# A change to a kernel

A Trainium2 kernel in Tile. Each change is traced through the code before it is run; then its result is given, and at the end why.

## The inputs

From the reference program:

~~~python
kernel_name = 'mk_gnn_resnorm_d4_gnn_r8_561e7b'
~~~

The reference program's inputs, by name, type and shape:

~~~text
x: float32 [12500, 16]
src: int32 [412500]
dst: int32 [412500]
edge_attr_16: float32 [412500, 16]
edge_type_8: int32 [412500]
L0_gnn_edge_emb: float32 [8, 256]
L0_gnn_w_ih: float32 [48, 16]
L0_gnn_w_hh: float32 [48, 16]
L0_gnn_b_ih: float32 [48]
L0_gnn_b_hh: float32 [48]
L1_gnn_We: float32 [16, 256]
L1_gnn_be: float32 [256]
L1_gnn_bias: float32 [16]
L2_gnn_W1: float32 [8, 16, 16]
L2_gnn_root1: float32 [16, 16]
L2_gnn_b1: float32 [16]
L2_gnn_W2: float32 [8, 16, 16]
L2_gnn_root2: float32 [16, 16]
L2_gnn_b2: float32 [16]
L3_gnn_W1: float32 [64, 32]
L3_gnn_b1: float32 [64]
L3_gnn_W2: float32 [16, 64]
L3_gnn_b2: float32 [16]
~~~

## The kernel

This version passes the check below.

~~~python
from contextlib import ExitStack
import concourse.bass as bass
import concourse.tile as tile
from concourse import mybir
from concourse._compat import with_exitstack
from concourse.masks import make_identity
F32 = mybir.dt.float32
BF16 = mybir.dt.bfloat16
F16 = mybir.dt.float16
I32 = mybir.dt.int32
AF = mybir.ActivationFunctionType
OP = mybir.AluOpType
AX = mybir.AxisListType
PSUM = bass.MemoryType.PSUM
P = 128
D = 16
R = 8
LO = 8
NBLK = 13
NHP = NBLK * P
NPAD = NHP * LO
NH = 1564
NBANK = 4
HB = NH // NBANK
NG = NBLK * LO
CB = NHP // 4
T = 104
G = 8
LN_EPS = 1e-5
@with_exitstack
def gnn_kernel(ctx: ExitStack, tc: tile.TileContext, a: dict, out: bass.AP):
    nc = tc.nc
    nch = a["src"].shape[0] // (P * T)
    n_nodes = out.shape[0]
    const = ctx.enter_context(tc.tile_pool(name="const", bufs=1))
    state = ctx.enter_context(tc.tile_pool(name="state", bufs=1))
    dram = ctx.enter_context(tc.tile_pool(name="dram", bufs=1, space=bass.MemoryType.DRAM))
    ident = const.tile([P, P], F32, name="ident")
    make_identity(nc, ident)
    iota_h = const.tile([P, NH], F16, name="iota_h")
    iota8 = const.tile([P, LO], F32, name="iota8")
    with tc.tile_pool(name="iota", bufs=1) as work:
        iota_i = work.tile([P, NH], I32, name="iota_i")
        nc.gpsimd.iota(iota_i, pattern=[[1, NH]], base=0, channel_multiplier=0)
        nc.vector.tensor_copy(iota_h, iota_i)
        nc.vector.tensor_copy(iota8, iota_i[:, :LO])
    zeros = const.tile([P, 512], BF16, name="zeros")
    nc.vector.memset(zeros, 0.0)
    eps = const.tile([P, 1], F32, name="eps")
    nc.vector.memset(eps, LN_EPS)
    part_i = const.tile([P, 1], I32, name="part_i")
    nc.gpsimd.iota(part_i, pattern=[[0, 1]], base=0, channel_multiplier=1)
    part_lo = const.tile([P, 1], I32, name="part_lo")
    nc.vector.tensor_scalar(part_lo, part_i, 4, None, op0=OP.logical_shift_right)
    part_f = const.tile([P, 1], F32, name="part_f")
    nc.vector.tensor_copy(part_f, part_lo)
    mean_m = const.tile([P, LO, D], F32, name="mean_m")
    nc.vector.tensor_scalar(
        mean_m, iota8[:, :, None].to_broadcast([P, LO, D]), part_f, 1.0 / D, op0=OP.is_equal, op1=OP.mult
    )
    mean_m = mean_m.rearrange("p l f -> p (l f)")
    mid_ctx = ctx.enter_context(ExitStack())
    src = state.tile([P, nch * T], I32, name="src")
    dst = state.tile([P, nch * T], I32, name="dst")
    sum_t = state.tile([P, NHP], F32, name="sum_t")
    dis = state.tile([P, NG], F32, name="dis")
    x3 = state.tile([P, NG, D], F32, name="x3")
    mid = mid_ctx.enter_context(tc.tile_pool(name="mid", bufs=1))
    typ = mid.tile([P, nch * T], I32, name="typ")
    src_typ = mid.tile([P, nch * T], I32, name="src_typ")
    norm = mid.tile([P, nch * T], F32, name="norm")
    for n, (to, name) in enumerate(((src, "src"), (typ, "edge_type_8"), (dst, "dst"))):
        eng = (nc.sync, nc.scalar)[n % 2]
        eng.dma_start(
            to.rearrange("p (c t) -> p c t", t=T), a[name].rearrange("(c p t) -> p c t", p=P, t=T)
        )
    nc.vector.scalar_tensor_tensor(src_typ, src, float(R), typ, op0=OP.mult, op1=OP.add)
    def edges(arr, iv):
        return arr[:, bass.ds(iv * T, T)]
    def diagonal(name, w, cols, pool=const):
        to = pool.tile([P, LO, cols], F32, name=name, bufs=1)
        nc.vector.memset(to, 0.0)
        for l in range(LO):
            (nc.sync, nc.scalar)[l % 2].dma_start(to[l * D : (l + 1) * D, l, :], w)
        return to
    def flat(w):
        return w.rearrange("p l c -> p (l c)")
    def column(name, w, j=0):
        to = const.tile([P, 1], F32, name=name)
        nc.sync.dma_start(to, w[:, j : j + 1])
        return to
    gates_i = [flat(diagonal(f"w_ih{j}", a["w_ih_t"][:, j * D : (j + 1) * D], D)) for j in range(3)]
    gates_h = [flat(diagonal(f"w_hh{j}", a["w_hh_t"][:, j * D : (j + 1) * D], D)) for j in range(3)]
    b_ih = [column(f"b_ih{j}", a["b_ih"], j) for j in range(3)]
    b_hh = [column(f"b_hh{j}", a["b_hh"], j) for j in range(3)]
    b_rz = []
    for j in range(2):
        both = const.tile([P, 1], F32, name=f"b_rz{j}")
        nc.vector.tensor_add(both, b_ih[j], b_hh[j])
        b_rz.append(both)
    l1_bias = column("l1_bias", a["l1_bias"])
    l2_b1 = column("l2_b1", a["l2_b1"])
    l2_b2 = column("l2_b2", a["l2_b2"])
    l3_b1 = column("l3_b1", a["l3_b1"])
    root1 = flat(diagonal("root1", a["l2_root1"], D))
    root2 = flat(diagonal("root2", a["l2_root2"], D))
    with_be = const.tile([P, LO, 2 * D], F32, name="with_be")
    nc.vector.memset(with_be, 0.0)
    nc.vector.tensor_copy(with_be[:, :, :D], ident.rearrange("p (l f) -> p l f", f=D))
    for l in range(LO):
        (nc.sync, nc.scalar)[l % 2].dma_start(with_be[l * D : (l + 1) * D, l, D:], a["l1_be"])
    w1_3 = const.tile([P, 4, P], F32, name="w1_3")
    nc.vector.memset(w1_3, 0.0)
    for j in range(4):
        for s in range(2):
            for v in range(2):
                k = (s ^ v) * D
                (nc.sync, nc.scalar)[v].dma_start(
                    w1_3[32 * j + s * D : 32 * j + (s + 1) * D, j, v * 64 : (v + 1) * 64],
                    a["l3_w1_t"][k : k + D, :],
                )
    w2_3 = const.tile([P, 2 * D], F32, name="w2_3")
    nc.vector.memset(w2_3, 0.0)
    for v in range(2):
        nc.sync.dma_start(w2_3[v * 64 : (v + 1) * 64, v * D : (v + 1) * D], a["l3_w2_t"])
    b2_3 = const.tile([P, D], F32, name="b2_3")
    nc.sync.dma_start(b2_3, a["l3_b2"].to_broadcast([P, D]))
    def rows_of(dst_rows, src_t, psum):
        for b0 in range(0, NBLK, 4):
            n = min(4, NBLK - b0)
            tp = psum.tile([P, 4, P], F32, name="tp", bufs=2)
            for b in range(n):
                nc.tensor.transpose(tp[:, b, :], src_t[:, (b0 + b) * P : (b0 + b + 1) * P], ident)
            nc.scalar.copy(dst_rows[:, b0 * P : (b0 + n) * P], tp[:, :n, :].rearrange("p b f -> p (b f)"))
    def layer_norm_t(y, s, work, psum):
        for c in range(0, NHP, CB):
            cols = slice(c, c + CB)
            mean = psum.tile([P, CB], F32, name="ln_mean")
            nc.tensor.matmul(mean, mean_m, s[:, cols], start=True, stop=True)
            d = work.tile([P, CB], F32, name="ln_d")
            nc.vector.tensor_sub(d, s[:, cols], mean)
            sq = work.tile([P, CB], F32, name="ln_sq")
            nc.vector.tensor_mul(sq, d, d)
            var = psum.tile([P, CB], F32, name="ln_var")
            nc.tensor.matmul(var, mean_m, sq, start=True, stop=True)
            sd = work.tile([P, CB], F32, name="ln_sd")
            nc.scalar.activation(sd, var, AF.Sqrt, bias=eps)
            inv = work.tile([P, CB], F32, name="ln_inv")
            nc.vector.reciprocal(inv, sd)
            nc.vector.tensor_mul(y[:, cols], d, inv)
    def bc(v):
        return v[:, :, None].to_broadcast([P, NG, D])
    def layer_norm_rows(y, s, work):
        m = work.tile([P, NG], F32, name="lr_m")
        nc.vector.tensor_reduce(m, s, AX.X, OP.add)
        nc.vector.tensor_scalar(m, m, 1.0 / D, None, op0=OP.mult)
        d = work.tile([P, NG, D], F32, name="lr_d")
        nc.vector.tensor_sub(d, s, bc(m))
        sq = work.tile([P, NG, D], F32, name="lr_sq")
        nc.vector.tensor_mul(sq, d, d)
        v = work.tile([P, NG], F32, name="lr_v")
        nc.vector.tensor_reduce(v, sq, AX.X, OP.add)
        sd = work.tile([P, NG], F32, name="lr_sd")
        nc.scalar.activation(sd, v, AF.Sqrt, bias=eps, scale=1.0 / D)
        inv = work.tile([P, NG], F32, name="lr_inv")
        nc.vector.reciprocal(inv, sd)
        nc.vector.tensor_mul(y, d, bc(inv))
    def by_type_table(name, x_t, w, work, psum):
        tab = dram.tile([NPAD * R, D], F32, name=name)
        view = tab.rearrange("(b p r) m -> b p (r m)", p=P, r=LO * R)
        half = LO // 2 * R * D
        for b in range(NBLK):
            row = work.tile([P, 2, half], F32, name="tab_row", bufs=3)
            for h in range(2):
                ps = psum.tile([P, half], F32, name="tab_ps", bufs=2)
                nc.tensor.matmul(
                    ps, x_t[:, b * P : (b + 1) * P], flat(w)[:, h * half : (h + 1) * half], start=True, stop=True
                )
                nc.scalar.copy(row[:, h, :], ps)
            nc.sync.dma_start(view[b], row.rearrange("p h c -> p (h c)"))
        return tab
    def open_sum(psum, name="acc"):
        acc = psum.tile([P, NBANK, 512], F32, name=name, bufs=1)
        for b in range(NBANK):
            nc.tensor.matmul(acc[:, b, :HB], zeros[:, :P], zeros[:, :HB], start=True, stop=False, skip_group_check=True)
        return acc
    def close_sum(acc, to):
        for b in range(NBANK):
            nc.tensor.matmul(acc[:, b, :HB], zeros[:, :P], zeros[:, :HB], start=False, stop=True, skip_group_check=True)
        nc.vector.memset(to[:, NH:], 0.0)
        for b in range(NBANK):
            if b % 2:
                nc.scalar.copy(to[:, b * HB : (b + 1) * HB], acc[:, b, :HB])
            else:
                nc.vector.tensor_copy(to[:, b * HB : (b + 1) * HB], acc[:, b, :HB])
    def split(idx, hi, lo, work):
        hi_i = work.tile([P, T], I32, name="hi_i")
        nc.vector.tensor_scalar(hi_i, idx, 3, None, op0=OP.logical_shift_right)
        nc.vector.tensor_copy(hi, hi_i)
        lo_i = work.tile([P, T], I32, name="lo_i")
        nc.vector.tensor_scalar(lo_i, idx, LO - 1, None, op0=OP.bitwise_and)
        nc.vector.tensor_copy(lo, lo_i)
    def gather(to, tab, idx, t):
        nc.gpsimd.indirect_dma_start(
            out=to, out_offset=None, in_=tab, in_offset=bass.IndirectOffsetOnAxis(ap=idx[:, t : t + 1], axis=0)
        )
    def one_hot(work, name, value, n, bufs=3):
        oh = work.tile([P, n], BF16, name=name, bufs=bufs)
        nc.vector.tensor_scalar(oh, iota_h[:, :n], value, None, op0=OP.is_equal)
        return oh
    def add_messages(acc, msg, hi, lo, work):
        lo_oh = work.tile([P, G, LO], BF16, name="lo_oh")
        nc.vector.tensor_tensor(
            lo_oh,
            lo[:, :, None].to_broadcast([P, G, LO]),
            iota8[:, None, :].to_broadcast([P, G, LO]),
            op=OP.is_equal,
        )
        p0 = work.tile([P, G, D], BF16, name="part0")
        nc.scalar.copy(p0, msg)
        r1 = work.tile([P, G, D], F32, name="rest1")
        nc.vector.tensor_sub(r1, msg, p0)
        p1 = work.tile([P, G, D], BF16, name="part1")
        nc.scalar.copy(p1, r1)
        p2 = work.tile([P, G, D], BF16, name="part2")
        nc.vector.tensor_sub(p2, r1, p1)
        placed = []
        for k, part in enumerate((p0, p1, p2)):
            st = work.tile([P, G, LO, D], BF16, name=f"placed{k}")
            nc.vector.tensor_tensor(
                st,
                lo_oh[:, :, :, None].to_broadcast([P, G, LO, D]),
                part[:, :, None, :].to_broadcast([P, G, LO, D]),
                op=OP.mult,
            )
            placed.append(st)
        for t in range(G):
            hi_oh = one_hot(work, "hi_oh", hi[:, t : t + 1], NH, bufs=4)
            for st in placed:
                for b in range(NBANK):
                    nc.tensor.matmul(
                        acc[:, b, :HB],
                        st[:, t].rearrange("p l f -> p (l f)"),
                        hi_oh[:, b * HB : (b + 1) * HB],
                        start=False,
                        stop=False,
                        skip_group_check=True,
                    )
    def over_chunks(stages, name):
        with tc.tile_pool(name=name + "_pipe", bufs=1) as pipe_pool:
            tc.For_i_pipelined(stages, 0, nch, pool=pipe_pool, unroll=2, name=name)
    x0_t = mid.tile([P, NHP], F32, name="x0_t")
    x1_t = mid.tile([P, NHP], F32, name="x1_t")
    x2_t = mid.tile([P, NHP], F32, name="x2_t")
    with tc.tile_pool(name="n0", bufs=2) as work, tc.tile_pool(name="n0p", bufs=2, space=PSUM) as psum:
        x_rows = work.tile([P, NBLK, LO * D], F32, name="x_rows", bufs=1)
        nc.sync.dma_start(x_rows, a["x"].rearrange("(b p l) m -> p b (l m)", p=P, l=LO))
        rows_of(x0_t, x_rows.rearrange("p b f -> p (b f)"), psum)
        w_0 = diagonal("w_0", a["l0_emb_t"], R * D, work)
        tab0 = by_type_table("tab0", x0_t, w_0, work, psum)
    with tc.tile_pool(name="e0", bufs=2) as work, tc.tile_pool(name="e0p", bufs=1, space=PSUM) as psum:
        acc = open_sum(psum)
        NC2 = NG * R // 2
        cnt_ps = psum.tile([P, 2, 512], F32, name="cnt_ps", bufs=1)
        deg_ps = psum.tile([P, 512], F32, name="deg_ps", bufs=1)
        for to in (cnt_ps[:, 0, :NC2], cnt_ps[:, 1, :NC2], deg_ps[:, :NG]):
            nc.tensor.matmul(to, zeros[:, :P], zeros[:, : to.shape[1]], start=True, stop=False, skip_group_check=True)
        def fetch0(pipe, iv):
            msg = pipe.intermediate_tile([P, T, D], F32, name="msg0")
            key = pipe.intermediate_tile([P, T], I32, name="key0")
            hi = pipe.intermediate_tile([P, T], F32, name="hi0")
            lo = pipe.intermediate_tile([P, T], F32, name="lo0")
            at = [pipe.intermediate_tile([P, T], F32, name=f"at{k}") for k in range(4)]
            nc.gpsimd.tensor_copy(key, edges(src_typ, iv))
            for t in range(T):
                gather(msg[:, t, :], tab0, key, t)
            split(edges(dst, iv), hi, lo, work)
            for idx, row, col, by_type in ((dst, at[0], at[1], True), (src, at[2], at[3], False)):
                p_i = work.tile([P, T], I32, name="p_i")
                nc.vector.tensor_scalar(
                    p_i, edges(idx, iv), 3, P - 1, op0=OP.logical_shift_right, op1=OP.bitwise_and
                )
                nc.vector.tensor_copy(row, p_i)
                b_i = work.tile([P, T], I32, name="b_i")
                nc.vector.tensor_scalar(b_i, edges(idx, iv), 10, None, op0=OP.logical_shift_right)
                l_i = work.tile([P, T], I32, name="l_i")
                nc.vector.tensor_scalar(l_i, edges(idx, iv), LO - 1, None, op0=OP.bitwise_and)
                node = work.tile([P, T], F32, name="node") if by_type else col
                nc.vector.scalar_tensor_tensor(node, b_i, float(LO), l_i, op0=OP.mult, op1=OP.add)
                if by_type:
                    nc.vector.scalar_tensor_tensor(col, node, float(R), edges(typ, iv), op0=OP.mult, op1=OP.add)
            return (msg, hi, lo, *at)
        def sum0(pipe, iv, got):
            msg, hi, lo, row_d, col_d, row_s, col_s = got
            for g in range(0, T, G):
                s = slice(g, g + G)
                add_messages(acc, msg[:, s, :], hi[:, s], lo[:, s], work)
                for t in range(g, g + G):
                    c = slice(t, t + 1)
                    in_row = one_hot(work, "in_row", row_d[:, c], P)
                    in_col = one_hot(work, "in_col", col_d[:, c], NG * R)
                    for h in range(2):
                        nc.tensor.matmul(
                            cnt_ps[:, h, :NC2], in_row, in_col[:, h * NC2 : (h + 1) * NC2],
                            start=False, stop=False, skip_group_check=True,
                        )
                    out_row = one_hot(work, "out_row", row_s[:, c], P)
                    out_col = one_hot(work, "out_col", col_s[:, c], NG)
                    nc.tensor.matmul(deg_ps[:, :NG], out_row, out_col, start=False, stop=False, skip_group_check=True)
        over_chunks([fetch0, sum0], "layer0")
        close_sum(acc, sum_t)
        for to in (cnt_ps[:, 0, :NC2], cnt_ps[:, 1, :NC2], deg_ps[:, :NG]):
            nc.tensor.matmul(to, zeros[:, :P], zeros[:, : to.shape[1]], start=False, stop=True, skip_group_check=True)
        cnt = work.tile([P, NG, R], F32, name="cnt", bufs=1)
        cnt_f = cnt.rearrange("p n r -> p (n r)")
        for h in range(2):
            nc.vector.tensor_copy(cnt_f[:, h * NC2 : (h + 1) * NC2], cnt_ps[:, h, :NC2])
        deg = work.tile([P, NG], F32, name="deg")
        nc.vector.tensor_reduce(deg, cnt, AX.X, OP.add)
        nc.vector.tensor_add(deg, deg, deg_ps[:, :NG])
        nc.vector.tensor_scalar(deg, deg, 1e-5, None, op0=OP.max)
        root = work.tile([P, NG], F32, name="root")
        nc.scalar.activation(root, deg, AF.Sqrt)
        nc.vector.reciprocal(dis, root)
        nc.vector.tensor_scalar(cnt, cnt, 1.0, None, op0=OP.max)
        inv_cnt = work.tile([P, NG * R], F32, name="inv_cnt")
        nc.vector.reciprocal(inv_cnt, cnt_f)
        tab_n = dram.tile([NPAD * R, 1], F32, name="tab_n")
        nc.sync.dma_start(
            tab_n.rearrange("(b p r) o -> p b (r o)", p=P, r=LO * R), inv_cnt.rearrange("p (b r) -> p b r", b=NBLK)
        )
    with tc.tile_pool(name="n1", bufs=2) as work, tc.tile_pool(name="n1p", bufs=1, space=PSUM) as psum:
        pre_t = work.tile([P, NHP], F32, name="pre_t", bufs=1)
        for c in range(0, NHP, CB):
            cols = slice(c, c + CB)
            m, x = sum_t[:, cols], x0_t[:, cols]
            gate = []
            for j in range(2):
                ps = psum.tile([P, CB], F32, name=f"gate_ps{j}")
                nc.tensor.matmul(ps, gates_i[j], m, start=True, stop=False)
                nc.tensor.matmul(ps, gates_h[j], x, start=False, stop=True)
                g = work.tile([P, CB], F32, name=f"gate{j}")
                nc.scalar.activation(g, ps, AF.Sigmoid, bias=b_rz[j])
                gate.append(g)
            i_n = psum.tile([P, CB], F32, name="i_n")
            nc.tensor.matmul(i_n, gates_i[2], m, start=True, stop=True)
            h_n = psum.tile([P, CB], F32, name="h_n")
            nc.tensor.matmul(h_n, gates_h[2], x, start=True, stop=True)
            rh = work.tile([P, CB], F32, name="rh")
            nc.vector.scalar_tensor_tensor(rh, h_n, b_hh[2], gate[0], op0=OP.add, op1=OP.mult)
            nc.vector.tensor_add(rh, rh, i_n)
            n = work.tile([P, CB], F32, name="n")
            nc.scalar.activation(n, rh, AF.Tanh, bias=b_ih[2])
            d = work.tile([P, CB], F32, name="d")
            nc.vector.tensor_sub(d, x, n)
            nc.vector.tensor_mul(d, d, gate[1])
            nc.vector.tensor_add(d, d, n)
            nc.vector.tensor_add(pre_t[:, cols], d, x)
        layer_norm_t(x1_t, pre_t, work, psum)
        tab1 = dram.tile([NPAD, 2 * D], F32, name="tab1")
        view1 = tab1.rearrange("(b p l) m -> b p (l m)", p=P, l=LO)
        dst_typ = typ
        nc.vector.scalar_tensor_tensor(dst_typ, dst, float(R), typ, op0=OP.mult, op1=OP.add)
        for b in range(NBLK):
            ps = psum.tile([P, LO * 2 * D], F32, name="tab1_ps", bufs=2)
            nc.tensor.matmul(ps, x1_t[:, b * P : (b + 1) * P], flat(with_be), start=True, stop=True)
            row = work.tile([P, LO * 2 * D], F32, name="tab1_row")
            nc.scalar.copy(row, ps)
            nc.sync.dma_start(view1[b], row)
    ea = a["edge_attr_16"].rearrange("(c p t) k -> c p (t k)", p=P, t=T)
    with tc.tile_pool(name="e1", bufs=2) as work, tc.tile_pool(name="e1p", bufs=1, space=PSUM) as psum:
        w_e = diagonal("w_e", a["l1_we"], D * D, work)
        acc = open_sum(psum)
        def fetch1(pipe, iv):
            row = pipe.intermediate_tile([P, T, 2 * D], F32, name="row1")
            at = pipe.intermediate_tile([P, T * D], F32, name="attr")
            idx = pipe.intermediate_tile([P, T], I32, name="idx1")
            key = pipe.intermediate_tile([P, T], I32, name="key1")
            w = pipe.intermediate_tile([P, T], F32, name="norm1")
            hi = pipe.intermediate_tile([P, T], F32, name="hi1")
            lo = pipe.intermediate_tile([P, T], F32, name="lo1")
            nc.sync.dma_start(at, ea[bass.ds(iv, 1)].rearrange("o p m -> p (o m)"))
            nc.gpsimd.tensor_copy(idx, edges(src, iv))
            nc.gpsimd.tensor_copy(key, edges(dst_typ, iv))
            for t in range(T):
                gather(row[:, t, :], tab1, idx, t)
            for t in range(T):
                gather(w[:, t : t + 1], tab_n, key, t)
            split(edges(dst, iv), hi, lo, work)
            return row, at, w, hi, lo
        def sum1(pipe, iv, got):
            row, at, w, hi, lo = got
            nc.vector.tensor_copy(edges(norm, iv), w)
            for g in range(0, T, G):
                s = slice(g, g + G)
                tp = psum.tile([P, P], F32, name="attr_ps", bufs=1)
                nc.tensor.transpose(tp, at[:, g * D : (g + G) * D], ident)
                at_t = work.tile([P, P], F32, name="attr_t")
                nc.scalar.copy(at_t, tp)
                prod = work.tile([P, G, D, D], F32, name="prod")
                for j in range(0, G, 2):
                    ps = psum.tile([P, 2, D, D], F32, name="mat_ps", bufs=2)
                    for k in range(2):
                        nc.tensor.matmul(
                            ps[:, k].rearrange("p i o -> p (i o)"), at_t, w_e[:, j + k, :], start=True, stop=True
                        )
                    nc.vector.tensor_tensor(
                        prod[:, j : j + 2],
                        ps,
                        row[:, g + j : g + j + 2, :D, None].to_broadcast([P, 2, D, D]),
                        op=OP.mult,
                    )
                msg = work.tile([P, G, D], F32, name="msg1")
                nc.vector.tensor_reduce(msg, prod.rearrange("p g i o -> p g o i"), AX.X, OP.add)
                nc.vector.tensor_add(msg, msg, row[:, s, D:])
                add_messages(acc, msg, hi[:, s], lo[:, s], work)
        over_chunks([fetch1, sum1], "layer1")
        close_sum(acc, sum_t)
    with tc.tile_pool(name="n2", bufs=2) as work, tc.tile_pool(name="n2p", bufs=2, space=PSUM) as psum:
        pre_t = work.tile([P, NHP], F32, name="pre_t", bufs=1)
        nc.vector.scalar_tensor_tensor(pre_t, x1_t, l1_bias, x1_t, op0=OP.add, op1=OP.add)
        nc.vector.tensor_add(pre_t, pre_t, sum_t)
        layer_norm_t(x2_t, pre_t, work, psum)
        w_2a = diagonal("w_2a", a["l2_w1"], R * D, work)
        tab2a = by_type_table("tab2a", x2_t, w_2a, work, psum)
    def relational(tab, name):
        with tc.tile_pool(name=name, bufs=2) as work, tc.tile_pool(name=name + "p", bufs=1, space=PSUM) as psum:
            acc = open_sum(psum)
            def fetch2(pipe, iv):
                got = pipe.intermediate_tile([P, T, D], F32, name="row2")
                key = pipe.intermediate_tile([P, T], I32, name="key2")
                w = pipe.intermediate_tile([P, T], F32, name="norm2")
                hi = pipe.intermediate_tile([P, T], F32, name="hi2")
                lo = pipe.intermediate_tile([P, T], F32, name="lo2")
                nc.gpsimd.tensor_copy(key, edges(src_typ, iv))
                for t in range(T):
                    gather(got[:, t, :], tab, key, t)
                nc.vector.tensor_copy(w, edges(norm, iv))
                split(edges(dst, iv), hi, lo, work)
                return got, w, hi, lo
            def sum2(pipe, iv, tiles):
                got, w, hi, lo = tiles
                for g in range(0, T, G):
                    s = slice(g, g + G)
                    msg = work.tile([P, G, D], F32, name="msg2")
                    nc.vector.tensor_tensor(
                        msg, got[:, s, :], w[:, s, None].to_broadcast([P, G, D]), op=OP.mult
                    )
                    add_messages(acc, msg, hi[:, s], lo[:, s], work)
            over_chunks([fetch2, sum2], name)
            close_sum(acc, sum_t)
    def with_root(to, x_t, root, bias, func, psum):
        for c in range(0, NHP, CB):
            cols = slice(c, c + CB)
            ps = psum.tile([P, CB], F32, name="root_ps", bufs=2)
            nc.tensor.matmul(ps, root, x_t[:, cols], start=True, stop=True)
            nc.vector.tensor_add(to[:, cols], sum_t[:, cols], ps)
            nc.scalar.activation(to[:, cols], to[:, cols], func, bias=bias)
    relational(tab2a, "layer2a")
    h_t = x0_t
    with tc.tile_pool(name="n3", bufs=2) as work, tc.tile_pool(name="n3p", bufs=2, space=PSUM) as psum:
        with_root(h_t, x2_t, root1, l2_b1, AF.Relu, psum)
        w_2b = diagonal("w_2b", a["l2_w2"], R * D, work)
        tab2b = by_type_table("tab2b", h_t, w_2b, work, psum)
    relational(tab2b, "layer2b")
    with tc.tile_pool(name="n4", bufs=1) as work, tc.tile_pool(name="n4p", bufs=2, space=PSUM) as psum:
        o_t = x1_t
        with_root(o_t, h_t, root2, l2_b2, AF.Identity, psum)
        o = work.tile([P, NG, D], F32, name="o")
        rows_of(o.rearrange("p n f -> p (n f)"), o_t, psum)
        x2 = work.tile([P, NG, D], F32, name="x2")
        rows_of(x2.rearrange("p n f -> p (n f)"), x2_t, psum)
        top = work.tile([P, NG], F32, name="top")
        nc.vector.tensor_reduce(top, o, AX.X, OP.max)
        nc.vector.tensor_sub(o, o, bc(top))
        e = work.tile([P, NG, D], F32, name="e")
        nc.scalar.activation(e, o, AF.Exp)
        tot = work.tile([P, NG], F32, name="tot")
        nc.vector.tensor_reduce(tot, e, AX.X, OP.add)
        log = work.tile([P, NG], F32, name="log")
        nc.scalar.activation(log, tot, AF.Ln)
        nc.vector.tensor_sub(o, o, bc(log))
        nc.vector.tensor_add(o, o, x2)
        layer_norm_rows(x3, o, work)
        both = work.tile([P, NG, 2, D], F32, name="both")
        nc.scalar.copy(both[:, :, 0, :], x3)
        nc.vector.tensor_mul(both[:, :, 1, :], x3, bc(dis))
        tab3 = dram.tile([NPAD, 2 * D], F32, name="tab3")
        nc.sync.dma_start(
            tab3.rearrange("(b p l) m -> p b (l m)", p=P, l=LO), both.rearrange("p (b l) s f -> p b (l s f)", l=LO)
        )
    mid_ctx.close()
    with tc.tile_pool(name="e3", bufs=2) as work, tc.tile_pool(name="e3p", bufs=1, space=PSUM) as psum:
        acc = open_sum(psum)
        def fetch3(pipe, iv):
            row = pipe.intermediate_tile([P, T, 2, 2, D], F32, name="row3")
            idx = [pipe.intermediate_tile([P, T], I32, name=f"idx3{k}") for k in range(2)]
            hi = pipe.intermediate_tile([P, T, 2], F32, name="hi3")
            lo = pipe.intermediate_tile([P, T, 2], F32, name="lo3")
            for k, arr in enumerate((src, dst)):
                nc.gpsimd.tensor_copy(idx[k], edges(arr, iv))
            for t in range(T):
                for k in range(2):
                    gather(row[:, t, k].rearrange("p s f -> p (s f)"), tab3, idx[k], t)
            for k in range(2):
                split(idx[k], hi[:, :, k], lo[:, :, k], work)
            return row, hi, lo
        def reflect(to, v, x):
            full = [P, 2 * G, D]
            p = work.tile(full, F32, name="refl_p")
            nc.vector.tensor_mul(p, v, x)
            dot = work.tile([P, 2 * G], F32, name="refl_dot")
            nc.vector.tensor_reduce(dot, p, AX.X, OP.add)
            q = work.tile(full, F32, name="refl_q")
            nc.vector.tensor_mul(q, v, dot[:, :, None].to_broadcast(full))
            nc.vector.scalar_tensor_tensor(to, q, -2.0, x, op0=OP.mult, op1=OP.add)
        def sum3(pipe, iv, got):
            row, hi, lo = got
            full = [P, 2 * G, D]
            for g in range(0, T, G):
                s = slice(g, g + G)
                v = work.tile(full, F32, name="v")
                for q in range(0, G, 4):
                    x = work.tile([P, 4, 2, D], F32, name="x_q")
                    nc.scalar.copy(x, row[:, g + q : g + q + 4, :, 0, :])
                    tp = psum.tile([P, P], F32, name="x_ps", bufs=1)
                    nc.tensor.transpose(tp, x.rearrange("p t k f -> p (t k f)"), ident)
                    x_t = work.tile([P, P], F32, name="x_t")
                    nc.scalar.copy(x_t, tp)
                    hid_ps = psum.tile([P, 4, P], F32, name="hid_ps", bufs=2)
                    for j in range(4):
                        nc.tensor.matmul(hid_ps[:, j, :], w1_3[:, j, :], x_t, start=True, stop=True)
                    hid = work.tile([P, 4, P], F32, name="hid")
                    nc.scalar.activation(hid, hid_ps, AF.Relu, bias=l3_b1)
                    v_ps = psum.tile([P, 8, D], F32, name="v_ps", bufs=1)
                    for j in range(4):
                        nc.tensor.matmul(
                            v_ps[:, 2 * j : 2 * j + 2, :].rearrange("p k f -> p (k f)"), hid[:, j, :], w2_3,
                            start=True, stop=True,
                        )
                    nc.vector.tensor_tensor(
                        v[:, 2 * q : 2 * q + 8, :], v_ps, b2_3[:, None, :].to_broadcast([P, 8, D]), op=OP.add
                    )
                sq = work.tile(full, F32, name="sq")
                nc.vector.tensor_mul(sq, v, v)
                n2 = work.tile([P, 2 * G], F32, name="n2")
                nc.vector.tensor_reduce(n2, sq, AX.X, OP.add)
                nc.vector.tensor_scalar(n2, n2, 1e-24, None, op0=OP.max)
                nrm = work.tile([P, 2 * G], F32, name="nrm")
                nc.scalar.activation(nrm, n2, AF.Sqrt)
                inv = work.tile([P, 2 * G], F32, name="inv")
                nc.vector.reciprocal(inv, nrm)
                nc.vector.tensor_mul(v, v, inv[:, :, None].to_broadcast(full))
                xs = work.tile(full, F32, name="xs")
                nc.scalar.copy(xs, row[:, s, :, 1, :].rearrange("p t k f -> p (t k) f"))
                once = work.tile(full, F32, name="once")
                reflect(once, v, xs)
                swapped = work.tile([P, G, 2, D], F32, name="swapped")
                pairs = once.rearrange("p (t k) f -> p t k f", k=2)
                for k in range(2):
                    nc.scalar.copy(swapped[:, :, k, :], pairs[:, :, 1 - k, :])
                msg = work.tile(full, F32, name="msg3")
                reflect(msg, v, swapped.rearrange("p t k f -> p (t k) f"))
                hi_g = hi[:, s, :].rearrange("p t k -> p (t k)")
                lo_g = lo[:, s, :].rearrange("p t k -> p (t k)")
                for h in range(0, 2 * G, G):
                    add_messages(acc, msg[:, h : h + G, :], hi_g[:, h : h + G], lo_g[:, h : h + G], work)
        over_chunks([fetch3, sum3], "layer3")
        close_sum(acc, sum_t)
    with tc.tile_pool(name="n5", bufs=1) as work, tc.tile_pool(name="n5p", bufs=2, space=PSUM) as psum:
        y = work.tile([P, NG, D], F32, name="y")
        rows_of(y.rearrange("p n f -> p (n f)"), sum_t, psum)
        nc.vector.tensor_mul(y, y, bc(dis))
        nc.vector.tensor_add(y, y, x3)
        nc.vector.tensor_scalar(y, y, 0.0, None, op0=OP.max)
        nc.vector.tensor_add(y, y, x3)
        res = work.tile([P, NG, D], F32, name="res")
        layer_norm_rows(res, y, work)
        rows = res.rearrange("p (b l) f -> p b (l f)", l=LO)
        nb = n_nodes // (P * LO)
        at = nb * P * LO
        nc.sync.dma_start(out[:at].rearrange("(b p l) m -> p b (l m)", p=P, l=LO), rows[:, :nb, :])
        np_ = (n_nodes - at) // LO
        if np_:
            nc.scalar.dma_start(
                out[at : at + np_ * LO].rearrange("(p l) m -> p (l m)", l=LO), rows[:np_, nb, :]
            )
        rest = n_nodes - at - np_ * LO
        if rest:
            nc.sync.dma_start(
                out[at + np_ * LO :].rearrange("(o l) m -> o (l m)", o=1), rows[np_ : np_ + 1, nb, : rest * D]
            )
def _laid_out(i):
    import numpy as np
    n, e = i["x"].shape[0], i["src"].shape[0]
    assert n < NH * LO and n <= NPAD
    e_pad = -e % (P * T)
    def lo_copies(v):
        return np.ascontiguousarray(np.tile(v, (LO,) + (1,) * (v.ndim - 1)))
    z = np.zeros
    return {
        "x": np.concatenate([i["x"], z((NPAD - n, D), i["x"].dtype)]),
        "src": np.concatenate([i["src"], np.full(e_pad, n, i["src"].dtype)]),
        "dst": np.concatenate([i["dst"], np.full(e_pad, n, i["dst"].dtype)]),
        "edge_type_8": np.concatenate([i["edge_type_8"], z(e_pad, i["edge_type_8"].dtype)]),
        "edge_attr_16": np.concatenate([i["edge_attr_16"], z((e_pad, D), i["edge_attr_16"].dtype)]),
        "l0_emb_t": i["L0_gnn_edge_emb"].reshape(R, D, D).transpose(2, 0, 1).reshape(D, R * D),
        "w_ih_t": i["L0_gnn_w_ih"].T,
        "w_hh_t": i["L0_gnn_w_hh"].T,
        "b_ih": lo_copies(i["L0_gnn_b_ih"].reshape(3, D).T),
        "b_hh": lo_copies(i["L0_gnn_b_hh"].reshape(3, D).T),
        "l1_we": i["L1_gnn_We"],
        "l1_be": i["L1_gnn_be"].reshape(D, D),
        "l1_bias": lo_copies(i["L1_gnn_bias"].reshape(D, 1)),
        "l2_w1": i["L2_gnn_W1"].transpose(1, 0, 2).reshape(D, R * D),
        "l2_root1": i["L2_gnn_root1"],
        "l2_b1": lo_copies(i["L2_gnn_b1"].reshape(D, 1)),
        "l2_w2": i["L2_gnn_W2"].transpose(1, 0, 2).reshape(D, R * D),
        "l2_root2": i["L2_gnn_root2"],
        "l2_b2": lo_copies(i["L2_gnn_b2"].reshape(D, 1)),
        "l3_w1_t": i["L3_gnn_W1"].T,
        "l3_b1": np.tile(i["L3_gnn_b1"].reshape(64, 1), (2, 1)),
        "l3_w2_t": i["L3_gnn_W2"].T,
        "l3_b2": i["L3_gnn_b2"].reshape(1, D),
    }
def _program(arrays, n_nodes):
    import concourse.bacc as bacc
    nc = bacc.Bacc("TRN2", target_bir_lowering=False, num_devices=1)
    aps = {
        name: nc.dram_tensor(f"in_{name}", v.shape, mybir.dt.from_np(v.dtype), kind="ExternalInput").ap()
        for name, v in arrays.items()
    }
    out = nc.dram_tensor("out", (n_nodes, D), F32, kind="ExternalOutput").ap()
    with tile.TileContext(nc) as tc:
        gnn_kernel(tc, aps, out)
    return nc
def kernel(**inputs):
    import numpy as np
    from concourse.bass_utils import run_bass_kernel_spmd
    i = {k: np.asarray(v) for k, v in inputs.items()}
    arrays = {k: np.ascontiguousarray(v) for k, v in _laid_out(i).items()}
    nc = _program(arrays, i["x"].shape[0])
    r = run_bass_kernel_spmd(nc, [{f"in_{k}": v for k, v in arrays.items()}], core_ids=[0])
    return r.results[0]["out"]
~~~

## The check

Each version is built for the chip and then run in the instruction-level simulator with its race detector on. The run must end, and the outputs must be finite and agree with the reference within bounds. A version can fail by a data race, a semaphore race, a deadlock, NaN or inf, wrong values, a read of memory that it has not written, or a refusal by the build. The simulator fills memory that was never written with NaN and refuses most reads of bytes that still belong to an earlier tile. Tile gives a tile its slot at its first write; tiles of one tag take their slots in the order in which the code first writes them, while other ready work may be reordered; a deadlock over slots is found when the kernel is built. The race detector takes semaphore waits and drains, with what follows from them, as order. Queue order serves between TensorE's matmuls and transposes, except in the row-tile case below; on another engine it does not order a compute instruction's write after an earlier compute instruction's read, whatever the distance. It also counts as data races, when nothing orders them, two engines on one PSUM bank and 32-partition quadrant, reads included; two matmuls from different row tiles of one tiling mode into one bank and quadrant; and two Pool instructions in which different Q7 cores both read or both write the same 16 partitions, the cores being counted from each operand's start partition. A wait on an engine's compute instruction covers its earlier compute instructions. Most reads of SBUF or PSUM bytes last written under another tensor's name are refused, padding included.

## Change 1, to the kernel above

~~~diff
--- before.py
+++ after.py
@@ -208,7 +208,7 @@
         oh = work.tile([P, n], BF16, name=name, bufs=bufs)
         nc.vector.tensor_scalar(oh, iota_h[:, :n], value, None, op0=OP.is_equal)
         return oh
-    def add_messages(acc, msg, hi, lo, work):
+    def place(msg, lo, work):
         lo_oh = work.tile([P, G, LO], BF16, name="lo_oh")
         nc.vector.tensor_tensor(
             lo_oh,
@@ -216,38 +216,57 @@
             iota8[:, None, :].to_broadcast([P, G, LO]),
             op=OP.is_equal,
         )
+        placed = []
+        def at_lo(part):
+            st = work.tile([P, G, LO, D], BF16, name=f"placed{len(placed)}")
+            nc.vector.tensor_tensor(
+                st,
+                lo_oh[:, :, :, None].to_broadcast([P, G, LO, D]),
+                part[:, :, None, :].to_broadcast([P, G, LO, D]),
+                op=OP.mult,
+            )
+            placed.append(st.rearrange("p g l f -> p g (l f)"))
         p0 = work.tile([P, G, D], BF16, name="part0")
         nc.scalar.copy(p0, msg)
         r1 = work.tile([P, G, D], F32, name="rest1")
         nc.vector.tensor_sub(r1, msg, p0)
         p1 = work.tile([P, G, D], BF16, name="part1")
         nc.scalar.copy(p1, r1)
+        at_lo(p0)
+        yield
         p2 = work.tile([P, G, D], BF16, name="part2")
         nc.vector.tensor_sub(p2, r1, p1)
-        placed = []
-        for k, part in enumerate((p0, p1, p2)):
-            st = work.tile([P, G, LO, D], BF16, name=f"placed{k}")
-            nc.vector.tensor_tensor(
-                st,
-                lo_oh[:, :, :, None].to_broadcast([P, G, LO, D]),
-                part[:, :, None, :].to_broadcast([P, G, LO, D]),
-                op=OP.mult,
-            )
-            placed.append(st)
-        for t in range(G):
-            hi_oh = one_hot(work, "hi_oh", hi[:, t : t + 1], NH, bufs=4)
-            for st in placed:
-                for b in range(NBANK):
-                    nc.tensor.matmul(
-                        acc[:, b, :HB],
-                        st[:, t].rearrange("p l f -> p (l f)"),
-                        hi_oh[:, b * HB : (b + 1) * HB],
-                        start=False,
-                        stop=False,
-                        skip_group_check=True,
-                    )
+        at_lo(p1)
+        at_lo(p2)
+        return placed
+    def add_message(acc, placed, t, hi, work):
+        hi_oh = one_hot(work, "hi_oh", hi, NH, bufs=4)
+        for st in placed:
+            for b in range(NBANK):
+                nc.tensor.matmul(
+                    acc[:, b, :HB], st[:, t, :], hi_oh[:, b * HB : (b + 1) * HB],
+                    start=False, stop=False, skip_group_check=True,
+                )
+    def over_groups(prepare, add):
+        def rest(steps):
+            while True:
+                try:
+                    next(steps)
+                except StopIteration as e:
+                    return e.value
+        ready = rest(prepare(0))
+        for g in range(T // G):
+            steps = prepare(g + 1) if g + 1 < T // G else iter(())
+            found = None
+            for t, it in ready:
+                add(g * G, t, it)
+                try:
+                    next(steps)
+                except StopIteration as e:
+                    found = e.value if e.value is not None else found
+            ready = found if found is not None else rest(steps)
     def over_chunks(stages, name):
-        with tc.tile_pool(name=name + "_pipe", bufs=1) as pipe_pool:
+        with tc.tile_pool(name=name + "_pipe", bufs=1) as pipe_pool, tc.manual_schedule():
             tc.For_i_pipelined(stages, 0, nch, pool=pipe_pool, unroll=2, name=name)
     x0_t = mid.tile([P, NHP], F32, name="x0_t")
     x1_t = mid.tile([P, NHP], F32, name="x1_t")
@@ -292,21 +311,24 @@
             return (msg, hi, lo, *at)
         def sum0(pipe, iv, got):
             msg, hi, lo, row_d, col_d, row_s, col_s = got
-            for g in range(0, T, G):
-                s = slice(g, g + G)
-                add_messages(acc, msg[:, s, :], hi[:, s], lo[:, s], work)
-                for t in range(g, g + G):
-                    c = slice(t, t + 1)
-                    in_row = one_hot(work, "in_row", row_d[:, c], P)
-                    in_col = one_hot(work, "in_col", col_d[:, c], NG * R)
-                    for h in range(2):
-                        nc.tensor.matmul(
-                            cnt_ps[:, h, :NC2], in_row, in_col[:, h * NC2 : (h + 1) * NC2],
-                            start=False, stop=False, skip_group_check=True,
-                        )
-                    out_row = one_hot(work, "out_row", row_s[:, c], P)
-                    out_col = one_hot(work, "out_col", col_s[:, c], NG)
-                    nc.tensor.matmul(deg_ps[:, :NG], out_row, out_col, start=False, stop=False, skip_group_check=True)
+            def prepare(g):
+                s = slice(g * G, (g + 1) * G)
+                placed = yield from place(msg[:, s, :], lo[:, s], work)
+                return [(t, placed) for t in range(G)]
+            def add(g0, t, placed):
+                c = slice(g0 + t, g0 + t + 1)
+                add_message(acc, placed, t, hi[:, c], work)
+                in_row = one_hot(work, "in_row", row_d[:, c], P)
+                in_col = one_hot(work, "in_col", col_d[:, c], NG * R)
+                for h in range(2):
+                    nc.tensor.matmul(
+                        cnt_ps[:, h, :NC2], in_row, in_col[:, h * NC2 : (h + 1) * NC2],
+                        start=False, stop=False, skip_group_check=True,
+                    )
+                out_row = one_hot(work, "out_row", row_s[:, c], P)
+                out_col = one_hot(work, "out_col", col_s[:, c], NG)
+                nc.tensor.matmul(deg_ps[:, :NG], out_row, out_col, start=False, stop=False, skip_group_check=True)
+            over_groups(prepare, add)
         over_chunks([fetch0, sum0], "layer0")
         close_sum(acc, sum_t)
         for to in (cnt_ps[:, 0, :NC2], cnt_ps[:, 1, :NC2], deg_ps[:, :NG]):
@@ -391,29 +413,41 @@
         def sum1(pipe, iv, got):
             row, at, w, hi, lo = got
             nc.vector.tensor_copy(edges(norm, iv), w)
-            for g in range(0, T, G):
-                s = slice(g, g + G)
+            def prepare(g):
+                s = slice(g * G, (g + 1) * G)
                 tp = psum.tile([P, P], F32, name="attr_ps", bufs=1)
-                nc.tensor.transpose(tp, at[:, g * D : (g + G) * D], ident)
+                nc.tensor.transpose(tp, at[:, g * G * D : (g + 1) * G * D], ident)
                 at_t = work.tile([P, P], F32, name="attr_t")
                 nc.scalar.copy(at_t, tp)
+                yield
                 prod = work.tile([P, G, D, D], F32, name="prod")
-                for j in range(0, G, 2):
+                def matrices(j):
                     ps = psum.tile([P, 2, D, D], F32, name="mat_ps", bufs=2)
                     for k in range(2):
                         nc.tensor.matmul(
                             ps[:, k].rearrange("p i o -> p (i o)"), at_t, w_e[:, j + k, :], start=True, stop=True
                         )
+                    return ps
+                ps = matrices(0)
+                for j in range(0, G, 2):
+                    yield
+                    after = matrices(j + 2) if j + 2 < G else None
                     nc.vector.tensor_tensor(
                         prod[:, j : j + 2],
                         ps,
-                        row[:, g + j : g + j + 2, :D, None].to_broadcast([P, 2, D, D]),
+                        row[:, g * G + j : g * G + j + 2, :D, None].to_broadcast([P, 2, D, D]),
                         op=OP.mult,
                     )
+                    ps = after
                 msg = work.tile([P, G, D], F32, name="msg1")
                 nc.vector.tensor_reduce(msg, prod.rearrange("p g i o -> p g o i"), AX.X, OP.add)
                 nc.vector.tensor_add(msg, msg, row[:, s, D:])
-                add_messages(acc, msg, hi[:, s], lo[:, s], work)
+                yield
+                placed = yield from place(msg, lo[:, s], work)
+                return [(t, placed) for t in range(G)]
+            def add(g0, t, placed):
+                add_message(acc, placed, t, hi[:, g0 + t : g0 + t + 1], work)
+            over_groups(prepare, add)
         over_chunks([fetch1, sum1], "layer1")
         close_sum(acc, sum_t)
     with tc.tile_pool(name="n2", bufs=2) as work, tc.tile_pool(name="n2p", bufs=2, space=PSUM) as psum:
@@ -440,13 +474,16 @@
                 return got, w, hi, lo
             def sum2(pipe, iv, tiles):
                 got, w, hi, lo = tiles
-                for g in range(0, T, G):
-                    s = slice(g, g + G)
+                def prepare(g):
+                    s = slice(g * G, (g + 1) * G)
                     msg = work.tile([P, G, D], F32, name="msg2")
-                    nc.vector.tensor_tensor(
-                        msg, got[:, s, :], w[:, s, None].to_broadcast([P, G, D]), op=OP.mult
-                    )
-                    add_messages(acc, msg, hi[:, s], lo[:, s], work)
+                    nc.vector.tensor_tensor(msg, got[:, s, :], w[:, s, None].to_broadcast([P, G, D]), op=OP.mult)
+                    yield
+                    placed = yield from place(msg, lo[:, s], work)
+                    return [(t, placed) for t in range(G)]
+                def add(g0, t, placed):
+                    add_message(acc, placed, t, hi[:, g0 + t : g0 + t + 1], work)
+                over_groups(prepare, add)
             over_chunks([fetch2, sum2], name)
             close_sum(acc, sum_t)
     def with_root(to, x_t, root, bias, func, psum):
@@ -513,34 +550,60 @@
             nc.vector.tensor_reduce(dot, p, AX.X, OP.add)
             q = work.tile(full, F32, name="refl_q")
             nc.vector.tensor_mul(q, v, dot[:, :, None].to_broadcast(full))
-            nc.vector.scalar_tensor_tensor(to, q, -2.0, x, op0=OP.mult, op1=OP.add)
+            for k in range(2):
+                nc.vector.scalar_tensor_tensor(to(k), q[:, k::2, :], -2.0, x[:, k::2, :], op0=OP.mult, op1=OP.add)
         def sum3(pipe, iv, got):
             row, hi, lo = got
             full = [P, 2 * G, D]
-            for g in range(0, T, G):
-                s = slice(g, g + G)
+            ends = row.rearrange("p t k s f -> p (t k) s f")
+            hi_e = hi.rearrange("p t k -> p (t k)")
+            lo_e = lo.rearrange("p t k -> p (t k)")
+            def prepare(g):
+                e0 = 2 * g * G
                 v = work.tile(full, F32, name="v")
-                for q in range(0, G, 4):
-                    x = work.tile([P, 4, 2, D], F32, name="x_q")
-                    nc.scalar.copy(x, row[:, g + q : g + q + 4, :, 0, :])
+                x = work.tile(full, F32, name="x")
+                nc.scalar.copy(x, ends[:, e0 : e0 + 2 * G, 0, :])
+                yield
+                def turned(q):
                     tp = psum.tile([P, P], F32, name="x_ps", bufs=1)
-                    nc.tensor.transpose(tp, x.rearrange("p t k f -> p (t k f)"), ident)
+                    nc.tensor.transpose(tp, x[:, 8 * q : 8 * q + 8, :].rearrange("p e f -> p (e f)"), ident)
                     x_t = work.tile([P, P], F32, name="x_t")
                     nc.scalar.copy(x_t, tp)
-                    hid_ps = psum.tile([P, 4, P], F32, name="hid_ps", bufs=2)
+                    return x_t
+                def hidden(x_t):
+                    ps = psum.tile([P, 4, P], F32, name="hid_ps", bufs=2)
                     for j in range(4):
-                        nc.tensor.matmul(hid_ps[:, j, :], w1_3[:, j, :], x_t, start=True, stop=True)
+                        nc.tensor.matmul(ps[:, j, :], w1_3[:, j, :], x_t, start=True, stop=True)
                     hid = work.tile([P, 4, P], F32, name="hid")
-                    nc.scalar.activation(hid, hid_ps, AF.Relu, bias=l3_b1)
-                    v_ps = psum.tile([P, 8, D], F32, name="v_ps", bufs=1)
+                    nc.scalar.activation(hid, ps, AF.Relu, bias=l3_b1)
+                    return hid
+                def normals(hid):
+                    ps = psum.tile([P, 8, D], F32, name="v_ps", bufs=1)
                     for j in range(4):
                         nc.tensor.matmul(
-                            v_ps[:, 2 * j : 2 * j + 2, :].rearrange("p k f -> p (k f)"), hid[:, j, :], w2_3,
+                            ps[:, 2 * j : 2 * j + 2, :].rearrange("p k f -> p (k f)"), hid[:, j, :], w2_3,
                             start=True, stop=True,
                         )
+                    return ps
+                def biased(q, ps):
                     nc.vector.tensor_tensor(
-                        v[:, 2 * q : 2 * q + 8, :], v_ps, b2_3[:, None, :].to_broadcast([P, 8, D]), op=OP.add
+                        v[:, 8 * q : 8 * q + 8, :], ps, b2_3[:, None, :].to_broadcast([P, 8, D]), op=OP.add
                     )
+                x_0 = turned(0)
+                yield
+                hid_0 = hidden(x_0)
+                x_1 = turned(1)
+                yield
+                hid_1 = hidden(x_1)
+                yield
+                v_0 = normals(hid_0)
+                yield
+                yield
+                biased(0, v_0)
+                v_1 = normals(hid_1)
+                yield
+                yield
+                biased(1, v_1)
                 sq = work.tile(full, F32, name="sq")
                 nc.vector.tensor_mul(sq, v, v)
                 n2 = work.tile([P, 2 * G], F32, name="n2")
@@ -548,23 +611,27 @@
                 nc.vector.tensor_scalar(n2, n2, 1e-24, None, op0=OP.max)
                 nrm = work.tile([P, 2 * G], F32, name="nrm")
                 nc.scalar.activation(nrm, n2, AF.Sqrt)
+                yield
                 inv = work.tile([P, 2 * G], F32, name="inv")
                 nc.vector.reciprocal(inv, nrm)
                 nc.vector.tensor_mul(v, v, inv[:, :, None].to_broadcast(full))
-                xs = work.tile(full, F32, name="xs")
-                nc.scalar.copy(xs, row[:, s, :, 1, :].rearrange("p t k f -> p (t k) f"))
+                yield
                 once = work.tile(full, F32, name="once")
-                reflect(once, v, xs)
-                swapped = work.tile([P, G, 2, D], F32, name="swapped")
-                pairs = once.rearrange("p (t k) f -> p t k f", k=2)
-                for k in range(2):
-                    nc.scalar.copy(swapped[:, :, k, :], pairs[:, :, 1 - k, :])
+                reflect(lambda k: once[:, 1 - k :: 2, :], v, ends[:, e0 : e0 + 2 * G, 1, :])
+                yield
                 msg = work.tile(full, F32, name="msg3")
-                reflect(msg, v, swapped.rearrange("p t k f -> p (t k) f"))
-                hi_g = hi[:, s, :].rearrange("p t k -> p (t k)")
-                lo_g = lo[:, s, :].rearrange("p t k -> p (t k)")
+                reflect(lambda k: msg[:, k::2, :], v, once)
+                yield
+                tiles = []
                 for h in range(0, 2 * G, G):
-                    add_messages(acc, msg[:, h : h + G, :], hi_g[:, h : h + G], lo_g[:, h : h + G], work)
+                    placed = yield from place(msg[:, h : h + G, :], lo_e[:, e0 + h : e0 + h + G], work)
+                    tiles += [(h + t, (placed, t)) for t in range(G)]
+                    yield
+                return tiles
+            def add(g0, e, it):
+                placed, t = it
+                add_message(acc, placed, t, hi_e[:, 2 * g0 + e : 2 * g0 + e + 1], work)
+            over_groups(prepare, add)
         over_chunks([fetch3, sum3], "layer3")
         close_sum(acc, sum_t)
     with tc.tile_pool(name="n5", bufs=1) as work, tc.tile_pool(name="n5p", bufs=2, space=PSUM) as psum:
~~~

### Trace

1. The hunks, in order.
- `add_messages` splits into generator `place` (tags `lo_oh`, `part0..2`, `rest1`, `placed0..2`) and `add_message` (tag `hi_oh`, bufs=4, the four `acc` banks).
- New `over_groups` calls `add` once per ready item and advances the next group's `prepare` by one `next(steps)` after each.
- `over_chunks` enters `tc.manual_schedule()`.
- `sum0` prepares through `place`; `add` holds the count and degree matmuls.
- `sum1` becomes a generator over `attr_ps` (1), `mat_ps` (2), `attr_t`, `prod`, `msg1`.
- `sum2` does the same with `msg2`.
- `reflect` writes through `to(k)` on stride-2 views.
- `sum3`: `x_q`, `xs` and `swapped` go, `x` of `[P, 16, 16]` comes, two `place` calls run per group, and 16 items are ready.

2. Generator mechanics. T // G = 13. For g=0, `rest(prepare(0))` runs everything and returns the list. `prepare(g + 1)` then receives one `next` after each add. If it ends inside the loop, `found` keeps the list, since later calls raise StopIteration with value None and `found` is retained. If it does not, `rest(steps)` finishes it. At g=12, `iter(())` gives None, and `ready = None` is never iterated. Each group is prepared and added exactly once, so this closes.

3. `sum0` and slots. Pool `e0` has bufs=2. Can a `placed` tile be written before its slot is free? The list for group g uses one slot of each `placed` tag. The list for g+1 uses the other, written after adds 0 and 1. The tile it replaces belongs to g-1, whose last add precedes these adds. `hi_oh` has four slots and each is consumed within its own add; `in_row`, `in_col`, `out_row` and `out_col` have three. Closed by the order `add(g * G, t, it)` before `next(steps)`, with one list per group.

4. `sum1` calls: 1 transposes and copies; 2 issues `matrices(0)`; 3, 4, 5 issue matrices(2), (4), (6) with products 0, 2, 4; 6 has product 6, the reduce and the add, with `msg` ready; 7 runs `place` to its yield; 8 finishes it. That is eight calls for eight adds. `mat_ps` has at most two live: at call 3, ps(0) and ps(2); at call 4, ps(4) takes ps(0)'s slot, whose only reader was emitted in call 3. `attr_ps` is read by `nc.scalar.copy(at_t, tp)` in the same call. The `placed` count matches step 3. `sum2` is `msg2`, one yield, then `place`: three calls, the same slots. Both close.

5. `reflect` and the swap. Before: swapped[k] = once[1-k]. Now `once[:, 1 - k :: 2, :]` receives the result for v and x at parity k, so parity 1-k of `once` holds end k: the same arrangement. The second reflect uses `v` at parity k with `once` at parity k, as before. Both k write all 16 rows before `once` is read. `ends` flattens (t k) at stride 2*D and selects s=1, the former `xs` data. The operands are SBUF fp32 from partition 0. Values agree.

6. `sum3` small tags. `x_ps` (1): `turned(0)` is copied out in its own call before `turned(1)`. `hid_ps` (2) and `hid` (2): hid_0 and hid_1 are live together, and hid_0 is last read in call 5. `v_ps` (1): `biased(0, v_0)` precedes `normals(hid_1)` in call 7. `x_t` (2) holds x_0 and x_1. No early reuse here.

7. `sum3` `placed` tags. Pool `e3` has bufs=2, and `place` names its first tile `placed0` each time. A group makes two such tiles, for h=0 and h=8. Call them A0 and B0 for group 0: both slots are full when `ready` has its 16 items. Items 0..7 read A0, items 8..15 read B0.

8. Calls of `prepare(1)`, counted at each yield: 1 `x` copy; 2 x_0; 3 hid_0 and x_1; 4 hid_1; 5 v_0; 6 empty; 7 biased(0) and v_1; 8 empty; 9 biased(1) to `nrm`; 10 `inv` and the scaling of `v`; 11 `once`; 12 `msg`; 13 `place` h=0 up to `at_lo(p0)`; 14 its rest; 15 `place` h=8 up to `at_lo(p0)`; 16 its rest. Call n comes after the add of item n-1.

9. Call 13 writes C0 = `placed0`, after item 12. It takes A0's slot; A0's last reader was item 7. Free. Call 14 takes the slots of A1 and A2, also free.

10. Call 15 writes D0 = `placed0`, after item 14. Its slot is B0's. Is B0 finished? Item 15 is `(h + t, (placed, t))` with h=8, t=7; its `st[:, t, :]` reads B0 and is emitted by the sixteenth add, after call 15. So D0's first write stands before B0's last readers. Call 16 is after item 15, so `placed1` and `placed2` are safe; only `placed0` is one call early.

11. Would reordering rescue it? D0's write is a `nc.vector.tensor_tensor`. Item 15's matmuls need `hi_oh` from `nc.vector.tensor_scalar`, emitted after D0 on the same engine. If that order is kept, the vector engine waits at D0 for B0's release, the release waits for item 15's matmuls, and these wait for a `hi_oh` behind D0. VectorE is strict FIFO, as the Trainium skill's TensorE page says in its queue-depth passage, so nothing passes D0. A free scheduler could place the `hi_oh` write first, as it has a different tag. The change, however, puts the loop under `tc.manual_schedule()`, whose body is not printed; its name and the hand interleaving indicate that code order is kept. The cycle rests on that reading.

12. Other stages under a kept order. `fetch0` writes `p_i`, `b_i`, `l_i` twice each with two slots, each read right after; `split` uses `hi_i` and `lo_i` the same way. `fetch3` gathers into pipe tiles. No second cycle shows. SBUF in `e3` changes by less than it frees: `x` adds 1 KiB per buffer against `x_q` (0.5), `xs` (1) and `swapped` (1). PSUM tags and bufs are unchanged.

13. Weighing. Data flow, arithmetic, PSUM use and space hold. The one fault is in layer 3, at the first transition from group 0 to group 1: the fourth `placed0` tile needs a slot whose tile is still to be read by item 15, and the vector instruction feeding that read lies behind the write. With code order kept, a slot deadlock is expected when the kernel is built, ahead of any simulation. The remaining doubt is whether the manual schedule really holds this order.

Verdict before the run: it deadlocks (chance of passing: 10 in 100).

### Result

The version deadlocked.

~~~text
DeadlockException: Deadlock detected!
Tile placed0_31687 (needed by I-31688, InstTensorTensor from kernel.py::222) is waiting for a slot of tag 'placed0' (without tag= or offset=, a tile's tag is its name) of pool 'e3' (bufs=2); all of that tag's slots are held by placed0_31380, placed0_31643.
If the tiles on a line above must be live at the same time, raise bufs= for their tag or give some of them another tag.
  line 709, in kernel: nc = _program(arrays, i["x"].shape[0])
  line 701, in _program: with tile.TileContext(nc) as tc:
~~~

## Trying a fix

Step 10 found this: `placed0_31687`, tag `placed0`, pool `e3` with bufs=2, is its D0; the holders `placed0_31380` and `placed0_31643` are likely its B0 and C0. One more `yield` before `place` moves D0 behind item 15 without spending SBUF.

~~~diff
--- before.py
+++ after.py
@@ -623,4 +623,5 @@
                 reflect(lambda k: msg[:, k::2, :], v, once)
                 yield
+                yield
                 tiles = []
                 for h in range(0, 2 * G, G):
~~~

C0 now comes in call 14, its other parts in call 15, and D0 in call 16, after item 15 has read B0. The generator's remainder runs in `rest(steps)`, so `found` staying None loses nothing. No tile or byte is added, and the other tags only move later. What remains is a fault in layer 3 that the deadlock hid, such as an error in the strided `reflect`; the trace found none. Chance of passing: 90 in 100.

The patched version passed the check.

The run confirms that the deadlock is gone and the patched version passes; it was not run on a chip. The patch cures the fault. It gives up the overlap of the next group's h=8 `placed0` with item 15: that tile, with its `lo_oh` and parts, now follows the sixteenth add. The extra `yield` could as well stand at another point of `prepare` before the second `place` call.

## Why change 1 failed

The message shows that a tile gets its slot only when one of the `bufs` slots of its tag is free. Where code order is kept, a first write that stands ahead of work that the holder's release still needs can therefore deadlock. Here a third `placed0` tile is wanted from two slots before item 15 has read its own. The original `add_messages` issued each tile's matmuls before the code came to the next tile of that tag.

On a chip. The build stops while the instructions are being ordered, so no program exists and nothing reaches a chip.

The trace in hindsight. The forecast before the first run was right, and by the real cause. Step 10 decided it: call 15 comes before item 15. Recounted, the sixteen yields of step 8 hold, as do the eight calls of step 4 and the claim that the h=8 `placed1` and `placed2` are written only in call 16, after the last add. Step 11 rested on the unprinted body of `tc.manual_schedule()`, and said so; the result fits its reading that code order is kept, though the message does not name that call. The choice of group 0 to group 1 is likely, not named by the message. The trace named no second fault, and the patched version, which differs by one `yield`, passed.

To carry over. When code is software-pipelined by hand and scheduled in code order, count, at each tile's first write, the earlier tiles of its tag that code further on still uses. Where there are `bufs` of them, a deadlock can follow, so move the write behind the last use of one of them or raise `bufs`.
